# A change to a kernel

A Trainium2 kernel in raw Bass. Each change is traced through the code before it is run; then its result is given, and at the end why.

## The inputs

From the reference program:

~~~python
kernel_name = 'mk_xattn_seq_d1_seqx_r4_a8b0ba'
_drawn_inputs = setup_inputs
def setup_inputs(seed: int=0):
    np.random.seed(seed)
    _w = jnp.asarray
    def _rec_inputs():
        import jax
        import jax.numpy as jnp
        _rk = jax.random.key(seed)
        x = -0.0003929 + 0.9999 * jax.random.normal(jax.random.fold_in(_rk, 1), (1, 2048, 256), jnp.float32)
        _lenS = 2048 - jax.random.randint(jax.random.fold_in(_rk, 7), (1,), 0, max(1, 2048 // 4) + 1, jnp.int32)
        _lenS2 = 1601 - jax.random.randint(jax.random.fold_in(_rk, 8), (1,), 0, max(1, 1601 // 4) + 1, jnp.int32)
        _ctx_1024P = jax.random.normal(jax.random.fold_in(_rk, 11), (1, 16, 256), jnp.float32)
        _ctx_1024c = jax.random.dirichlet(jax.random.fold_in(_rk, 511), 0.3 * jnp.ones((16,), jnp.float32), (1, 1601))
        _ctx_1024t = jnp.einsum('bsk,bkd->bsd', _ctx_1024c, _ctx_1024P)
        _ctx_1024t = _ctx_1024t * jax.lax.rsqrt(jnp.mean(jnp.square(_ctx_1024t)) + 1e-12) * 0.953939
        ctx_1024 = 0.000227908 + 0.99994 * (_ctx_1024t + 0.3 * jax.random.normal(jax.random.fold_in(_rk, 611), (1, 1601, 256), jnp.float32))
        itok_BxS_0_255 = jax.random.randint(jax.random.fold_in(_rk, 12), (1, 2048), 0, 64, jnp.int32)
        return (x, ctx_1024, itok_BxS_0_255)
    x, ctx_1024, itok_BxS_0_255 = _rec_inputs()
    def _L0_xattn_setup():
        import jax, jax.numpy as jnp
        import numpy as np
        import math
        EPS_RMS = 1.1920929e-07
        EPS_DEN = 1e-06
        def rmsnorm(x, gamma):
            ms = jnp.mean(x * x, axis=-1, keepdims=True)
            return x * jax.lax.rsqrt(ms + EPS_RMS) * gamma
        key = jax.random.key(seed)
        ks = jax.random.split(key, 8)
        B, T, K, D = (4, 1024, 64, 256)
        x_tokens = jax.random.normal(ks[0], (B, T, D), dtype=jnp.float32)
        ctx = jax.random.normal(ks[1], (B, K, D), dtype=jnp.float32)
        idx = jnp.sort(jax.random.randint(ks[2], (B, T), 0, K), axis=-1)
        s = 1.0 / math.sqrt(D)
        Wq = jax.random.normal(ks[3], (D, D), dtype=jnp.float32) * s
        Wk = jax.random.normal(ks[4], (D, D), dtype=jnp.float32) * s
        Wv = jax.random.normal(ks[5], (D, D), dtype=jnp.float32) * s
        Wo = jax.random.normal(ks[6], (D, D), dtype=jnp.float32) * s
        return {'x_tokens': x_tokens, 'ctx': ctx, 'ctx_index_per_token': idx, 'gamma_q': jnp.ones((D,), jnp.float32), 'gamma_kv': jnp.ones((D,), jnp.float32), 'Wq': Wq, 'Wk': Wk, 'Wv': Wv, 'Wo': Wo}
    _L0_xattn_all = _L0_xattn_setup()
    _L0_xattn_in = {k: v for k, v in _L0_xattn_all.items() if k in ('gamma_q', 'gamma_kv', 'Wq', 'Wk', 'Wv', 'Wo')}
    del _L0_xattn_all
    return {'x': x, 'ctx_1024': ctx_1024, 'itok_BxS_0_255': itok_BxS_0_255, 'L0_xattn_gamma_q': _L0_xattn_in['gamma_q'], 'L0_xattn_gamma_kv': _L0_xattn_in['gamma_kv'], 'L0_xattn_Wq': _L0_xattn_in['Wq'], 'L0_xattn_Wk': _L0_xattn_in['Wk'], 'L0_xattn_Wv': _L0_xattn_in['Wv'], 'L0_xattn_Wo': _L0_xattn_in['Wo']}
def setup_inputs(seed=0):
    import zlib
    import numpy as np
    out = dict(_drawn_inputs(seed))
    spreads = {'L0_xattn_gamma_q': (1.0, 0.2), 'L0_xattn_gamma_kv': (1.0, 0.2)}
    factors = {}
    for name, (base, spread) in spreads.items():
        noise = np.random.default_rng([zlib.crc32(name.encode()), seed]).standard_normal(out[name].shape)
        drawn = base * np.exp(spread * noise) if base else spread * noise
        out[name] = jnp.asarray(drawn.astype(out[name].dtype))
    for name, factor in factors.items():
        out[name] = (out[name] * factor).astype(out[name].dtype)
    return out
~~~

## The kernel

This version passes the check below. Parts that the changes do not touch are left out, as marked.

~~~python
from contextlib import ExitStack
import numpy as np
import concourse.bass as bass
from concourse import mybir
F32 = mybir.dt.float32
F32R = mybir.dt.float32r
I32 = mybir.dt.int32
ALU = mybir.AluOpType
ACT = mybir.ActivationFunctionType
AX_X = mybir.AxisListType.X
P = 128
EPS_RMS = 1.1920929e-07
EPS_DEN = 1e-06
HEADS = 16
NEIGHBOURS = 3
KEYS = 1601
HALF = P // 2
# ... lines 18 to 20 left out
def local_attention(nc, x, x_t, ctx, ctx_t, index_row, index_cols, wq_t, wkv_t, wo_t, y):
    T, D = x.shape
    HD = D // HEADS
    C = D // P
    PAIR = 2 * P
    PAIRS = T // PAIR
    LAST = PAIRS - 1
    ND = NEIGHBOURS * D
    G = 2 * ND
# ... lines 30 to 39 stand in the diff
        def sem(name):
            return stack.enter_context(nc.semaphore(name))
        wq = sb("wq", [P, C, D])
        wkv = sb("wkv", [P, C, 2 * D])
        wo = sb("wo", [P, C, D])
# ... lines 45 to 51 stand in the diff
        off_centre = sb("off_centre", [P, T // P])
# ... lines 53 to 69 stand in the diff
        bound = sb("bound", [P, T // P])
        onehot = sb("onehot", [P, T], F32R)
        q = sb("q", [P, 2, 2, D])
        prod = sb("prod", [P, G])
# ... lines 74 to 78 left out
        inverse = sb("inverse", [P, 2 * HEADS])
# ... lines 80 to 97 stand in the diff
        far_index = y_sb[:, 0, 1]
# ... lines 99 to 101 left out
        ps_k = stack.enter_context(nc.psum_tensor("ps_k", [P, G], F32))
# ... lines 103 to 111 stand in the diff
        in_v = sem("in_v")
        in_q = sem("in_q")
        in_o = sem("in_o")
        in_x_t = [sem(f"in_x_t_{part}") for part in range(X_T_PARTS)]
        in_x = [sem(f"in_x_{part}") for part in range(X_PARTS)]
        stored = sem("stored")
# ... lines 118 to 125 stand in the diff
        reach_part_turned = sem("reach_part_turned")
# ... lines 127 to 150 stand in the diff
        k_picked = sem("k_picked")
        v_picked = sem("v_picked")
        multiplied = sem("multiplied")
# ... lines 154 to 176 left out
        far_in = sem("far_in")
# ... lines 178 to 189 left out
        x_t_tiles = x_t.rearrange("(c p) t -> p c t", p=P)
# ... lines 191 to 197 stand in the diff
        BANK = 512
        last_t = [ps_v[:, a * BANK:a * BANK + D].rearrange("p (c t) -> p c t", c=C) for a in range(2)]
        last_y = [ps_v[:, 2 * BANK:2 * BANK + D], ps_k[:, 0:D]]
# ... lines 201 to 215 stand in the diff
        @block.sync
        def _(sp):
            def load_x_t(part):
                at = slice(X_T_CUTS[part] * PAIR, X_T_CUTS[part + 1] * PAIR)
                to = X_T_CUTS[part] % X_T_HELD * PAIR
                sp.dma_start(xt[:, :, to:to + at.stop - at.start], x_t_tiles[:, :, at]).then_inc(in_x_t[part], 16)
            def load_x(part):
                n = T // P // X_PARTS
                sp.dma_start(xs[:, part * n:(part + 1) * n], x_tiles[:, part * n:(part + 1) * n]).then_inc(in_x[part], 16)
# ... lines 225 to 239 stand in the diff
            load_x(2)
            load_x(3)
            sp.wait_ge(beyond_ready, 1)
# ... lines 243 to 251 stand in the diff
                store(p)
            sp.wait_ge(last_finished, 1)
            sp.dma_start(y_tiles[:, 2 * LAST - 2:2 * LAST], xs[:, 2 * LAST - 2:2 * LAST]).then_inc(stored, 16)
            for a in range(2):
                sp.wait_ge(last_finished, a + 2)
                n = 2 * LAST + a
                sp.dma_start(y_tiles[:, n], xs[:, n]).then_inc(stored, 16)
# ... lines 259 to 301 stand in the diff
                    wait_for(act, bound_ready, n)
                    nc.scalar.activation(x_sq[:], xs[:, n], ACT.Square, scale=SQUARE_SCALE,
                                         accum_out=bound[:, n:n + 1]).then_inc(bound_ready, 1)
            def copy_q(p):
                act.wait_ge(q_ready, p + 1)
                wait_for(act, multiplied, p - 1)
                nc.scalar.activation(q[:, p % 2], ps_qy[:], ACT.Copy).then_inc(q_copied, 1)
# ... lines 309 to 312 left out
            def copy_y(p):
# ... lines 314 to 318 left out
                nc.scalar.activation(y_buffer(p), ps_qy[:], ACT.Copy).then_inc(y_copied, 1)
            def weigh(p):
                act.wait_ge(scored, p + 1)
                wait_for(act, weighed, p)
                nc.scalar.activation(positive[:], score[:, p % 2], ACT.Relu).then_inc(clipped, 1)
# ... lines 324 to 332 stand in the diff
                    copy_y(p - 4)
                if p >= 3:
# ... lines 335 to 345 stand in the diff
            copy_turned(LAST - 4)
# ... lines 347 to 353 left out
            for a in range(2):
                act.wait_ge(last_turned, a + 1)
                nc.scalar.activation(o_t[:, LAST % 2, :, a * P:(a + 1) * P], last_t[a], ACT.Copy).then_inc(last_turned_copied, 1)
        @block.vector
# ... lines 358 to 395 stand in the diff
            nc.vector.tensor_reduce(reach_part[:], off_centre[:], AX_X, ALU.max,
                                    apply_absolute_value=True).then_inc(reach_part_ready, 1)
            take_mean(0)
            invert_norm(rescale, 0)
            dve.wait_ge(reach_part_turned, 1)
# ... lines 401 to 417 stand in the diff
                dve.wait_ge(far_cleared, 2)
                dve.wait_ge(far_key_ready, 1)
                dve.wait_ge(k_table["ready"], NEIGHBOURS)
# ... lines 421 to 434 stand in the diff
                                                ALU.mult).then_inc(far_alias_ready, 1)
                        dve.wait_ge(far_alias_ready, (b - 1) * PAIRS + p + 1)
                        nc.vector.scalar_tensor_tensor(out=far_index, in0=pair_index, scalar=KEYS + 1.0,
                                                       in1=far_alias, op0=ALU.min, op1=ALU.add).then_inc(far_index_ready, 1)
# ... lines 439 to 442 left out
                        for far, ps in ((far_k, ps_k), (far_v, ps_v)):
                            at = far[:, bass.ds(p, 1)].rearrange("p a g -> p (a g)")
                            nc.vector.tensor_tensor(at, at, ps[:], ALU.add).then_inc(far_added, 1)
                dve.wait_ge(far_added, 1 + 2 * PAIRS * (BLOCKS - 1))
            def join_far(p):
                with dve.If(is_beyond > 0):
# ... lines 449 to 452 left out
                    if p >= 2:
                        dve.wait_ge(v_picked, p - 1)
                        ps = values_bank(p - 2)
                        nc.vector.tensor_tensor(ps[:], ps[:], far_v[:, p - 2], ALU.add).then_inc(far_v_joined, 1)
                        dve.wait_ge(far_v_joined, p - 1)
            def multiply_keys(p):
                dve.wait_ge(k_picked, p + 1)
                dve.wait_ge(q_copied, p + 1)
                wait_for(dve, scored, p)
                nc.vector.tensor_tensor(prod[:].rearrange(by_pair, a=2, j=NEIGHBOURS),
# ... lines 463 to 468 stand in the diff
                nc.vector.tensor_reduce(score[:, p % 2], prod[:].rearrange("p (n d) -> p n d", d=HD), AX_X,
                                        ALU.add).then_inc(scored, 1)
# ... lines 471 to 494 left out
            def weigh_values(p, first=0, end=2):
# ... lines 496 to 498 left out
                at, n = slice(first * ND, end * ND), (end - first) * NH // 2
                return nc.vector.tensor_tensor(wv[:, p % 2, at].rearrange("p (n d) -> p n d", d=HD),
                                               values_bank(p)[:, at].rearrange("p (n d) -> p n d", d=HD),
                                               weight_n[:, p % 2, first * NH // 2:end * NH // 2].unsqueeze(2).to_broadcast([P, n, HD]),
# ... lines 503 to 509 stand in the diff
                    weigh_values(p - 2).then_inc(v_weighed, 1)
# ... lines 511 to 542 left out
            for a in range(2):
                dve.wait_ge(last_y_ready, a + 1)
                n = 2 * LAST + a
                nc.vector.tensor_tensor(xs[:, n], xs[:, n], last_y[a], ALU.add).then_inc(last_finished, 1)
        @block.gpsimd
# ... lines 548 to 585 stand in the diff
                w = wv[:, p % 2].rearrange(by_pair, a=2, j=NEIGHBOURS)
                nc.gpsimd.tensor_tensor(part[:], w[:, :, 0], w[:, :, 1], ALU.add).then_inc(half_summed, 1)
                pool.wait_ge(half_summed, p + 1)
                wait_for(pool, turned, p - 1)
                nc.gpsimd.tensor_tensor(o[:, p % 2], part[:], w[:, :, 2], ALU.add).then_inc(summed, 1)
            def normalise(p):
                pool.wait_ge(inverted, p + 1)
                wait_for(pool, v_weighed, p - 1)
                nc.gpsimd.tensor_tensor(weight_n[:, p % 2].rearrange("p (a j h) -> p a j h", a=2, j=NEIGHBOURS),
                                        weight[:, p % 2].rearrange("p (a j h) -> p a j h", a=2, j=NEIGHBOURS),
                                        inverse[:].rearrange("p (a h) -> p a h", a=2).unsqueeze(2).to_broadcast([P, 2, NEIGHBOURS, HEADS]),
                                        ALU.mult).then_inc(normalised, 1)
            def add_x(p):
# ... lines 599 to 605 stand in the diff
                    normalise(p + 1)
# ... lines 607 to 617 left out
            nc.gpsimd.tensor_tensor(part[:, 1], w[:, 1, 0], w[:, 1, 1], ALU.add).then_inc(half_summed, 1)
            pool.wait_ge(half_summed, LAST + 1)
            nc.gpsimd.tensor_tensor(o[:, (LAST - 1) % 2, 1], part[:, 1], w[:, 1, 2], ALU.add).then_inc(summed, 1)
            for p in (LAST - 4, LAST - 3, LAST - 2):
# ... lines 622 to 668 stand in the diff
                    pe.wait_ge(multiplied, PAIRS)
                else:
                    wait_for(pe, v_weighed, p)
                pick(values_bank(p), onehot[:, p * PAIR:(p + 1) * PAIR], table, 1).then_inc(v_picked, 1)
            def turn(p):
                pe.wait_ge(summed, p + 1)
                wait_for(pe, turned_copied, p)
                for a in range(2):
                    for c in range(C):
                        last = nc.tensor.transpose(ps_t[:, c, a * P:(a + 1) * P], o[:, p % 2, a, c * P:(c + 1) * P], ident[:])
                last.then_inc(turned, 1)
            def project_out_tile(p, a, to):
                for c in range(C):
                    last = nc.tensor.matmul(to, o_t[:, p % 2, c, a * P:(a + 1) * P], wo[:, c],
                                            start=c == 0, stop=c == C - 1)
                return last
            def project_out(p):
# ... lines 686 to 690 left out
                for a in range(2):
                    last = project_out_tile(p, a, ps_qy[:, a])
                last.then_inc(y_ready, 1)
            pe.wait_ge(ones_ready, 1)
            for _ in range(WARM_UPS):
                nc.tensor.matmul(ps_v[:, 0:P], ones[:], ones[:], start=True, stop=True)
            sum_context(0)
            pe.wait_ge(reach_part_ready, 1)
# ... lines 699 to 717 stand in the diff
                        pe.wait_ge(far_added, ((b - 1) * PAIRS + p) * 2 + 1)
                        pick(ps_k, far_onehot, far_table, 0)
# ... lines 720 to 737 stand in the diff
                    pick_values(p - 1)
# ... lines 739 to 749 left out
            def turn_last(a):
                pe.wait_ge(last_summed, a + 1)
                for c in range(C):
                    last = nc.tensor.transpose(last_t[a][:, c], o[:, LAST % 2, a, c * P:(c + 1) * P], ident[:])
# ... lines 754 to 793 left out
~~~

## The check

Each version is built for the chip and then run in the instruction-level simulator with its race detector on. The run must end, and the outputs must be finite and agree with the reference within bounds. A version can fail by a data race, a semaphore race, a deadlock, NaN or inf, wrong values, a read of memory that it has not written, or a refusal by the build. The simulator fills memory that was never written with NaN and refuses most reads of bytes that still belong to an earlier tile.

## Change 1, to the kernel above

~~~diff
--- before.py
+++ after.py
@@ -30,10 +30,11 @@
     NH = 2 * NEIGHBOURS * HEADS
     BOUND = EPS_DEN * HD
     SQUARE_SCALE = (BOUND / D) ** 0.5
+    ROW = HALF + 2
     X_T_PARTS = 5
     X_T_HELD = 6
     X_PARTS = 4
-    EARLY = 2 * PAIR
+    EARLY = 4 * PAIR
     with ExitStack() as stack:
         def sb(name, shape, dt=F32):
             return stack.enter_context(nc.sbuf_tensor(name, shape, dt))
@@ -45,7 +46,6 @@
         ident = sb("ident", [P, P])
         ones_root = sb("ones_root", [P, 1])
         ones = sb("ones", [P, P])
-        half_ident = sb("half_ident", [P, HALF])
         index_all = sb("index_all", [P, T], I32)
         index_part = sb("index_part", [P, T // P], I32)
         key = sb("key", [P, 1])
@@ -53,17 +53,16 @@
         reach_part = sb("reach_part", [P, 1])
         reach_max = sb("reach_max", [1, 1])
         beyond = sb("beyond", [1, 1], I32)
-        gammas_cx_t = sb("gammas_cx_t", [P, C, 2 + HALF + 2])
+        gammas_cx_t = sb("gammas_cx_t", [P, C, 2 + ROW])
         gq, gkv, cx_t = gammas_cx_t[:, :, 0:1], gammas_cx_t[:, :, 1:2], gammas_cx_t[:, :, 2:]
-        cx_sq = sb("cx_sq", [P, C, HALF + 2])
-        sums = sb("sums", [P, NEIGHBOURS])
+        cx_sq = sb("cx_sq", [P, C, ROW])
+        cx_g = sb("cx_g", [P, C, ROW])
         table = sb("table", [P, 2, ND], F32R)
-        mean_4th = sb("mean_4th", [P, NEIGHBOURS])
-        half_root = sb("half_root", [P, NEIGHBOURS])
-        half_root_inv = sb("half_root_inv", [P, NEIGHBOURS])
-        ratio = sb("ratio", [P, NEIGHBOURS])
-        root = sb("root", [P, NEIGHBOURS])
-        rescale = sb("rescale", [P, NEIGHBOURS])
+        mean_4th = sb("mean_4th", [ROW, 1])
+        half_root = sb("half_root", [ROW, 1])
+        double = sb("double", [ROW, 1])
+        double_inv = sb("double_inv", [ROW, 1])
+        rescale = sb("rescale", [ROW, 1])
         xs = sb("xs", [P, T // P, D])
         xt = sb("xt", [P, C, X_T_HELD * PAIR])
         x_sq = sb("x_sq", [P, D])
@@ -80,18 +79,17 @@
         weight_n = sb("weight_n", [P, 2, NH])
         wv = sb("wv", [P, 2, G])
         part = sb("part", [P, 2, D])
-        last_part = sb("last_part", [P, 2, D])
         o = sb("o", [P, 2, 2, D])
         o_t = sb("o_t", [P, 2, C, PAIR])
         y_sb = sb("y_sb", [P, 2, 2, D])
-        scaled_v = wv[:, 1, 0:ND]
-        by_column = "p (c j a v) -> p c j a v"
-        cx_tg = o_t[:].rearrange("p a c t -> p (a c t)")[:, 0:C * NEIGHBOURS * P].rearrange(by_column, c=C, j=NEIGHBOURS, a=2)
-        own_sums = y_sb[:, 1].rearrange("p a d -> p (a d)")[:, 0:NEIGHBOURS * HALF].rearrange("p (j v) -> p j v", j=NEIGHBOURS)
-        far_cx_t = sb("far_cx_t", [P, C, HALF + 2])
-        far_cx_tg = prod[:, 0:C * NEIGHBOURS * P].rearrange(by_column, c=C, j=NEIGHBOURS, a=2)
+        shift = sb("shift", [ROW, 2, NEIGHBOURS, P], F32R)
+        last_part = prod[:, 0:2 * D].rearrange("p (a d) -> p a d", a=2)
+        scaled_v = wv[0:ROW, 1, 0:D]
+        rows = onehot[0:ROW, T - 2 * D:T].rearrange("p (s d) -> p s d", s=2)
+        far_cx_t = sb("far_cx_t", [P, C, ROW])
+        far_cx_g = prod[:, 0:C * ROW].rearrange("p (c v) -> p c v", c=C)
         far_table = sb("far_table", [P, 2, ND], F32R)
-        far_rescale = sb("far_rescale", [P, NEIGHBOURS])
+        far_rescale = sb("far_rescale", [ROW, 1])
         far_key = sb("far_key", [P, 1])
         far_onehot = sb("far_onehot", [P, PAIR], F32R)
         far_alias = y_sb[:, 0, 0]
@@ -103,9 +101,11 @@
         ps_v = stack.enter_context(nc.psum_tensor("ps_v", [P, G], F32))
         ps_qy = stack.enter_context(nc.psum_tensor("ps_qy", [P, 2, D], F32))
         ps_t = stack.enter_context(nc.psum_tensor("ps_t", [P, C, PAIR], F32))
-        key_sums = ps_t[:, 0, 0:HALF + 2]
+        key_sums = ps_t[0:ROW, 1, 0:1]
+        centre = (ps_k[0:ROW, 0:D], ps_t[0:ROW, 0])
         in_index_part = sem("in_index_part")
-        in_cx_t = sem("in_cx_t")
+        in_cx_t = [sem(f"in_cx_t_{c}") for c in range(C)]
+        in_index_first = sem("in_index_first")
         in_index = sem("in_index")
         in_index_rest = sem("in_index_rest")
         in_k = sem("in_k")
@@ -118,8 +118,8 @@
         ones_ready = sem("ones_ready")
         ident_zero = sem("ident_zero")
         ident_ready = sem("ident_ready")
-        half_zero = sem("half_zero")
-        half_ident_ready = sem("half_ident_ready")
+        shift_zero = sem("shift_zero")
+        shift_ready = sem("shift_ready")
         key_ready = sem("key_ready")
         off_centre_ready = sem("off_centre_ready")
         reach_part_ready = sem("reach_part_ready")
@@ -127,24 +127,27 @@
         max_ready = sem("max_ready")
         beyond_ready = sem("beyond_ready")
         wq_ready = sem("wq_ready")
-        cx_tg_ready = sem("cx_tg_ready")
+        cx_g_ready = sem("cx_g_ready")
         cx_squared = sem("cx_squared")
         cx_summed = sem("cx_summed")
-        own_sums_ready = sem("own_sums_ready")
-        sums_ready = sem("sums_ready")
         mean_ready = sem("mean_ready")
         half_root_ready = sem("half_root_ready")
-        half_root_inv_ready = sem("half_root_inv_ready")
-        ratio_ready = sem("ratio_ready")
-        root_ready = sem("root_ready")
+        double_ready = sem("double_ready")
+        double_inv_ready = sem("double_inv_ready")
         rescale_ready = sem("rescale_ready")
-        k_table = dict(projected=sem("k_projected"), rounded=sem("k_rounded"), ready=sem("k_table_ready"))
+        k_table = dict(projected=sem("k_projected"), rounded=sem("k_rounded"), split=sem("k_split"),
+                       shifted=sem("k_shifted"), ready=sem("k_table_ready"))
         scaled_v_ready = sem("scaled_v_ready")
-        v_table = dict(projected=sem("v_projected"), rounded=sem("v_rounded"), ready=sem("v_table_ready"))
-        far_v_table = dict(projected=sem("far_v_projected"), rounded=sem("far_v_rounded"),
-                           ready=sem("far_v_table_ready"))
+        v_table = dict(projected=sem("v_projected"), rounded=sem("v_rounded"), split=sem("v_split"),
+                       shifted=sem("v_shifted"), ready=sem("v_table_ready"))
+        far_v_table = dict(projected=sem("far_v_projected"), rounded=sem("far_v_rounded"), split=sem("far_v_split"),
+                           shifted=sem("far_v_shifted"), ready=sem("far_v_table_ready"))
         onehot_ready = sem("onehot_ready")
         onehot_rest_ready = sem("onehot_rest_ready")
+        first_q_ready = sem("first_q_ready")
+        first_q_copied = sem("first_q_copied")
+        first_k_picked = sem("first_k_picked")
+        first_multiplied = sem("first_multiplied")
         q_ready = sem("q_ready")
         q_copied = sem("q_copied")
         bound_ready = sem("bound_ready")
@@ -191,7 +194,7 @@
         ctx_t_tiles = ctx_t.rearrange("(c p) k -> p c k", p=P)
         wkv_t_tiles = wkv_t.rearrange("(c p) n -> p c n", p=P)
         FAR_LOADS = 16
-        WARM_UPS = 5
+        WARM_UPS = 7
         def wait_for(eng, semaphore, value):
             if not isinstance(value, int) or value > 0:
                 eng.wait_ge(semaphore, value)
@@ -201,15 +204,9 @@
         by_pair = "p (a j d) -> p a j d"
         X_T_CUTS = (0, 1, 2, 4, 6, 8)
         X_T_OF = [part for part in range(X_T_PARTS) for _ in range(X_T_CUTS[part], X_T_CUTS[part + 1])]
-        def key_sums_around():
-            first = key_sums[:, 0:HALF]
-            return bass.AP(tensor=first.tensor, offset=first.offset, ap=[first.ap[0], [1, NEIGHBOURS], [1, HALF]])
-        def around_indices(columns, c):
-            first = columns[:, c, 0:HALF]
-            return bass.AP(tensor=first.tensor, offset=first.offset,
-                           ap=[first.ap[0], [1, NEIGHBOURS], [0, 2], [1, HALF]])
         def y_buffer(p):
             return q[:, (LAST - 1) % 2] if p == LAST - 2 else y_sb[:, p % 2]
+        shifted = [ps_v[:, j * BANK:j * BANK + D] for j in range(NEIGHBOURS)]
         turned_reach = ps_v[0:1, 2 * BANK:2 * BANK + P]
         def values_bank(p):
             return ps_k if p == LAST else ps_v
@@ -225,15 +222,16 @@
             def store(p):
                 sp.wait_ge(finished, p + 1)
                 sp.dma_start(y_tiles[:, 2 * p:2 * p + 2], xs[:, 2 * p:2 * p + 2]).then_inc(stored, 16)
+            sp.dma_start(gammas_cx_t[:, 1], ctx_t_tiles[:, 1, 0:2 + ROW]).then_inc(in_cx_t[1], 16)
             sp.dma_start(wkv[:, :, 0:D], wkv_t_tiles[:, :, 0:D]).then_inc(in_k, 16)
             sp.dma_start(wq[:], wq_t.rearrange("(c p) n -> p c n", p=P)).then_inc(in_q, 16)
             load_x_t(0)
-            sp.dma_start(index_all[:, 0:EARLY], index_row[:, 0:EARLY].broadcast_to([P, EARLY])).then_inc(in_index, 16)
+            sp.dma_start(index_all[:, PAIR:EARLY], index_row[:, PAIR:EARLY].broadcast_to([P, EARLY - PAIR])).then_inc(in_index, 16)
             load_x_t(1)
             sp.dma_start(wkv[:, :, D:2 * D], wkv_t_tiles[:, :, D:2 * D]).then_inc(in_v, 16)
             load_x(0)
+            load_x_t(2)
             sp.dma_start(index_all[:, EARLY:T], index_row[:, EARLY:T].broadcast_to([P, T - EARLY])).then_inc(in_index_rest, 16)
-            load_x_t(2)
             load_x(1)
             sp.dma_start(wo[:], wo_t.rearrange("(c p) n -> p c n", p=P)).then_inc(in_o, 16)
             load_x_t(3)
@@ -243,9 +241,9 @@
             is_beyond = sp.value_load(beyond[0:1, 0:1], min_val=0, max_val=1)
             with sp.If(is_beyond > 0):
                 with sp.Fori(1, BLOCKS) as b:
-                    sp.wait_ge(cx_tg_ready, b * C)
+                    sp.wait_ge(cx_g_ready, b * C)
                     sp.wait_ge(cx_squared, b)
-                    sp.dma_start(far_cx_t[:], ctx_t_tiles[:, :, bass.ds(b * HALF + 2, HALF + 2)]).then_inc(far_in, 16)
+                    sp.dma_start(far_cx_t[:], ctx_t_tiles[:, :, bass.ds(b * HALF + 2, ROW)]).then_inc(far_in, 16)
             sp.wait_ge(q_ready, 2)
             load_x_t(4)
             for p in range(LAST - 1):
@@ -259,43 +257,48 @@
             sp.wait_ge(stored, 16 * (PAIRS + 1))
         @block.scalar
         def _(act):
-            act.dma_start(gammas_cx_t[:], ctx_t_tiles[:, :, 0:2 + HALF + 2]).then_inc(in_cx_t, 16)
+            act.dma_start(gammas_cx_t[:, 0], ctx_t_tiles[:, 0, 0:2 + ROW]).then_inc(in_cx_t[0], 16)
             act.dma_start(index_part[:], index_cols).then_inc(in_index_part, 16)
+            act.dma_start(index_all[:, 0:PAIR], index_row[:, 0:PAIR].broadcast_to([P, PAIR])).then_inc(in_index_first, 16)
             def scale_context(to, columns):
                 for c in range(1, C, 2):
-                    nc.scalar.activation(to[:, c], around_indices(columns, c), ACT.Copy,
-                                         scale=gkv[:, c]).then_inc(cx_tg_ready, 1)
+                    nc.scalar.activation(to[:, c], columns[:, c], ACT.Copy, scale=gkv[:, c]).then_inc(cx_g_ready, 1)
             def square_context(columns, n):
                 wait_for(act, cx_summed, n)
                 nc.scalar.activation(cx_sq[:], columns, ACT.Square).then_inc(cx_squared, 1)
             def row_roots(n):
                 act.wait_ge(mean_ready, n + 1)
                 nc.scalar.activation(half_root[:], mean_4th[:], ACT.Sqrt).then_inc(half_root_ready, 1)
-            def round_table(to, kv, scale, steps, n):
-                ps = (ps_k, ps_v)[kv]
-                for j in range(NEIGHBOURS):
-                    act.wait_ge(steps["projected"], n * 2 + j // 2 + 1)
-                    nc.scalar.activation(to[:, kv, j * D:(j + 1) * D], ps[:, j * D:(j + 1) * D], ACT.Copy,
-                                         scale=scale[:, j:j + 1]).then_inc(steps["rounded"], 1)
+            def round_rows(kv, scale, steps, n):
+                act.wait_ge(steps["projected"], n + 1)
+                nc.scalar.activation(rows[:, 0], centre[kv], ACT.Copy, scale=scale[:]).then_inc(steps["rounded"], 1)
+            def fill_table(to, kv, steps, n, count):
+                for j in range(count):
+                    act.wait_ge(steps["shifted"], n * NEIGHBOURS + j + 1)
+                    nc.scalar.activation(to[:, kv, j * D:(j + 1) * D], shifted[j], ACT.Copy).then_inc(steps["ready"], 1)
             act.wait_ge(ones_ready, 1)
             nc.scalar.activation(ones_root[:], ones[:, 0:1], ACT.Sqrt)
-            act.wait_ge(in_cx_t, 16)
+            for c in range(C):
+                act.wait_ge(in_cx_t[c], 16)
             square_context(cx_t, 0)
-            scale_context(cx_tg, cx_t)
+            scale_context(cx_g, cx_t)
             row_roots(0)
             act.wait_ge(rescale_ready, 1)
-            round_table(table, 0, rescale, k_table, 0)
+            round_rows(0, rescale, k_table, 0)
             act.wait_ge(beyond_ready, 1)
             is_beyond = act.value_load(beyond[0:1, 0:1], min_val=0, max_val=1)
+            fill_table(table, 0, k_table, 0, 2)
             with act.If(is_beyond > 0):
                 with act.Fori(1, BLOCKS) as b:
                     act.wait_ge(far_in, b * FAR_LOADS)
                     square_context(far_cx_t[:], b)
-                    scale_context(far_cx_tg, far_cx_t)
+                    scale_context(far_cx_g, far_cx_t)
                     row_roots(b)
                     act.wait_ge(rescale_ready, b + 1)
-                    round_table(far_table, 0, far_rescale, k_table, b)
-                    round_table(far_table, 1, far_rescale, far_v_table, b - 1)
+                    round_rows(0, far_rescale, k_table, b)
+                    fill_table(far_table, 0, k_table, b, 2)
+                    round_rows(1, far_rescale, far_v_table, b - 1)
+                    fill_table(far_table, 1, far_v_table, b - 1, 2)
             def squares(p):
                 act.wait_ge(in_x[p * X_PARTS // PAIRS], 16)
                 for n in (2 * p, 2 * p + 1):
@@ -324,9 +327,14 @@
                 act.wait_ge(clipped, p + 1)
                 wait_for(act, normalised, p - 1)
                 nc.scalar.activation(weight[:, p % 2], positive[:], ACT.Square).then_inc(weighed, 1)
-            copy_q(0)
+            act.wait_ge(first_q_ready, 1)
+            nc.scalar.activation(q[:, 0, 0], ps_qy[:, 0], ACT.Copy).then_inc(first_q_copied, 1)
+            act.wait_ge(q_ready, 1)
+            nc.scalar.activation(q[:, 0, 1], ps_qy[:, 1], ACT.Copy).then_inc(q_copied, 1)
             squares(0)
             copy_q(1)
+            round_rows(1, rescale, v_table, 0)
+            nc.scalar.activation(scaled_v, centre[1], ACT.Copy, scale=rescale[:]).then_inc(scaled_v_ready, 1)
             squares(1)
             for p in range(LAST - 1):
                 if p >= 4:
@@ -335,11 +343,7 @@
                     copy_turned(p - 3)
                 weigh(p)
                 if p == 0:
-                    round_table(table, 1, rescale, v_table, 0)
-                    for j in range(NEIGHBOURS):
-                        at = slice(j * D, (j + 1) * D)
-                        nc.scalar.activation(scaled_v[HALF:P, at], ps_v[HALF:P, at], ACT.Copy,
-                                             scale=rescale[HALF:P, j:j + 1]).then_inc(scaled_v_ready, 1)
+                    fill_table(table, 1, v_table, 0, NEIGHBOURS)
                 copy_q(p + 2)
                 squares(p + 2)
             copy_y(LAST - 5)
@@ -358,38 +362,29 @@
         def _(dve):
             def scale_context(to, columns):
                 for c in range(0, C, 2):
-                    nc.vector.tensor_scalar(to[:, c], around_indices(columns, c), gkv[:, c], None,
-                                            ALU.mult).then_inc(cx_tg_ready, 1)
+                    nc.vector.tensor_scalar(to[:, c], columns[:, c], gkv[:, c], None, ALU.mult).then_inc(cx_g_ready, 1)
             def take_mean(n):
                 dve.wait_ge(cx_summed, n + 1)
-                if isinstance(n, int):
-                    dve.wait_ge(half_ident_ready, 1)
-                nc.vector.tensor_tensor(own_sums, key_sums_around(),
-                                        half_ident[:].unsqueeze(1).to_broadcast([P, NEIGHBOURS, HALF]),
-                                        ALU.mult).then_inc(own_sums_ready, 1)
-                dve.wait_ge(own_sums_ready, n + 1)
-                nc.vector.tensor_reduce(sums[:], own_sums, AX_X, ALU.add).then_inc(sums_ready, 1)
-                dve.wait_ge(sums_ready, n + 1)
-                nc.vector.tensor_scalar(mean_4th[:], sums[:], 0.25 / D, 0.25 * EPS_RMS, ALU.mult, ALU.add).then_inc(mean_ready, 1)
+                nc.vector.tensor_scalar(mean_4th[:], key_sums, 0.25 / D, 0.25 * EPS_RMS, ALU.mult, ALU.add).then_inc(mean_ready, 1)
             def invert_norm(to, n):
                 dve.wait_ge(half_root_ready, n + 1)
-                nc.vector.reciprocal(half_root_inv[:], half_root[:]).then_inc(half_root_inv_ready, 1)
-                dve.wait_ge(half_root_inv_ready, n + 1)
-                nc.vector.tensor_tensor(ratio[:], mean_4th[:], half_root_inv[:], ALU.mult).then_inc(ratio_ready, 1)
-                dve.wait_ge(ratio_ready, n + 1)
-                nc.vector.tensor_tensor(root[:], half_root[:], ratio[:], ALU.add).then_inc(root_ready, 1)
-                dve.wait_ge(root_ready, n + 1)
-                nc.vector.reciprocal(to[:], root[:]).then_inc(rescale_ready, 1)
-            def fill_table(to, kv, scale, steps, n):
-                ps = (ps_k, ps_v)[kv]
-                for j in range(NEIGHBOURS):
-                    at = slice(j * D, (j + 1) * D)
-                    dve.wait_ge(steps["rounded"], n * NEIGHBOURS + min(j // 2 * 2 + 2, NEIGHBOURS))
-                    nc.vector.scalar_tensor_tensor(out=to[HALF:P, kv, at], in0=ps[HALF:P, at],
-                                                   scalar=scale[HALF:P, j:j + 1], in1=to[HALF:P, kv, at].bitcast(F32),
-                                                   op0=ALU.mult, op1=ALU.subtract).then_inc(steps["ready"], 1)
-            dve.wait_ge(in_cx_t, 16)
-            scale_context(cx_tg, cx_t)
+                nc.vector.scalar_tensor_tensor(out=double[:], in0=half_root[:], scalar=half_root[:], in1=mean_4th[:],
+                                               op0=ALU.mult, op1=ALU.add).then_inc(double_ready, 1)
+                dve.wait_ge(double_ready, n + 1)
+                nc.vector.reciprocal(double_inv[:], double[:]).then_inc(double_inv_ready, 1)
+                dve.wait_ge(double_inv_ready, n + 1)
+                nc.vector.tensor_tensor(to[:], double_inv[:], half_root[:], ALU.mult).then_inc(rescale_ready, 1)
+            def split_rows(kv, scale, steps, n):
+                dve.wait_ge(steps["rounded"], n + 1)
+                nc.vector.scalar_tensor_tensor(out=rows[:, 1], in0=centre[kv], scalar=scale[:],
+                                               in1=rows[:, 0].bitcast(F32), op0=ALU.mult,
+                                               op1=ALU.subtract).then_inc(steps["split"], 1)
+            def fill_table(to, kv, steps, n):
+                dve.wait_ge(steps["shifted"], (n + 1) * NEIGHBOURS)
+                nc.vector.tensor_copy(to[:, kv, 2 * D:3 * D], shifted[2]).then_inc(steps["ready"], 1)
+            nc.vector.memset(shift[:], 0.0).then_inc(shift_zero, 1)
+            dve.wait_ge(in_cx_t[0], 16)
+            scale_context(cx_g, cx_t)
             dve.wait_ge(in_index_part, 16)
             nc.vector.tensor_scalar(off_centre[:], index_part[:], -(HALF - 1) / 2, None, ALU.add).then_inc(off_centre_ready, 1)
             dve.wait_ge(off_centre_ready, 1)
@@ -401,17 +396,19 @@
             nc.vector.tensor_reduce(reach_max[:], turned_reach, AX_X, ALU.max).then_inc(max_ready, 1)
             dve.wait_ge(max_ready, 1)
             nc.vector.tensor_scalar(beyond[:], reach_max[:], float(HALF // 2), None, ALU.is_gt).then_inc(beyond_ready, 1)
-            dve.wait_ge(beyond_ready, 1)
-            is_beyond = dve.value_load(beyond[0:1, 0:1], min_val=0, max_val=1)
             dve.wait_ge(key_ready, 2)
-            dve.wait_ge(in_index, 16)
+            dve.wait_ge(in_index_first, 16)
             nc.vector.tensor_scalar(onehot[:, 0:PAIR], index_all[:, 0:PAIR], key[:, 0:1], None,
                                     ALU.is_equal).then_inc(onehot_ready, 1)
             dve.wait_ge(rescale_ready, 1)
-            fill_table(table, 0, rescale, k_table, 0)
+            split_rows(0, rescale, k_table, 0)
+            dve.wait_ge(beyond_ready, 1)
+            is_beyond = dve.value_load(beyond[0:1, 0:1], min_val=0, max_val=1)
+            fill_table(table, 0, k_table, 0)
             with dve.If(is_beyond > 0):
                 dve.wait_ge(in_index_rest, 16)
                 dve.wait_ge(in_index, 16)
+                dve.wait_ge(in_index_first, 16)
                 nc.vector.memset(far_k[:], 0.0).then_inc(far_cleared, 1)
                 nc.vector.memset(far_v[:], 0.0).then_inc(far_cleared, 1)
                 nc.vector.tensor_copy(far_key[:], key[:]).then_inc(far_key_ready, 1)
@@ -421,14 +418,16 @@
                 nc.vector.memset(far_start[:], 0.0).then_inc(far_added, 1)
                 with dve.Fori(1, BLOCKS) as b:
                     dve.wait_ge(far_in, b * FAR_LOADS)
-                    scale_context(far_cx_tg, far_cx_t)
+                    scale_context(far_cx_g, far_cx_t)
                     nc.vector.tensor_scalar(far_key[:], far_key[:], float(HALF), None, ALU.add).then_inc(far_key_ready, 1)
                     dve.wait_ge(far_key_ready, b + 1)
                     take_mean(b)
                     invert_norm(far_rescale, b)
                     dve.wait_ge(rescale_ready, b + 1)
-                    fill_table(far_table, 0, far_rescale, k_table, b)
-                    fill_table(far_table, 1, far_rescale, far_v_table, b - 1)
+                    split_rows(0, far_rescale, k_table, b)
+                    fill_table(far_table, 0, k_table, b)
+                    split_rows(1, far_rescale, far_v_table, b - 1)
+                    fill_table(far_table, 1, far_v_table, b - 1)
                     with dve.Fori(0, PAIRS) as p:
                         pair_index = index_all[:, bass.ds(p * PAIR, PAIR)]
                         nc.vector.tensor_scalar(far_alias, pair_index, -1.0, ALIAS + 1.0, ALU.is_equal,
@@ -463,6 +462,11 @@
                                         ps_k[:].rearrange(by_pair, a=2, j=NEIGHBOURS),
                                         q[:, p % 2].unsqueeze(2).to_broadcast([P, 2, NEIGHBOURS, D]),
                                         ALU.mult).then_inc(multiplied, 1)
+            def multiply_first(a):
+                at = slice(a * ND, (a + 1) * ND)
+                return nc.vector.tensor_tensor(prod[:, at].rearrange("p (j d) -> p j d", j=NEIGHBOURS),
+                                               ps_k[:, at].rearrange("p (j d) -> p j d", j=NEIGHBOURS),
+                                               q[:, 0, a].unsqueeze(1).to_broadcast([P, NEIGHBOURS, D]), ALU.mult)
             def sum_heads(p):
                 dve.wait_ge(multiplied, p + 1)
                 wait_for(dve, clipped, p - 1)
@@ -503,7 +507,16 @@
                                                ALU.mult)
             for p in range(PAIRS):
                 join_far(p)
-                multiply_keys(p)
+                if p == 0:
+                    dve.wait_ge(first_k_picked, 1)
+                    dve.wait_ge(first_q_copied, 1)
+                    multiply_first(0).then_inc(first_multiplied, 1)
+                    dve.wait_ge(k_picked, 1)
+                    dve.wait_ge(q_copied, 1)
+                    multiply_first(1).then_inc(multiplied, 1)
+                    dve.wait_ge(first_multiplied, 1)
+                else:
+                    multiply_keys(p)
                 if p >= 1:
                     sum_weights(p - 1)
                 if p == LAST:
@@ -548,38 +561,39 @@
         def _(pool):
             nc.gpsimd.memset(ones[:], 1.0).then_inc(ones_ready, 1)
             nc.gpsimd.memset(ident[:], 0.0).then_inc(ident_zero, 1)
-            nc.gpsimd.memset(half_ident[:], 0.0).then_inc(half_zero, 1)
             pool.wait_ge(ident_zero, 1)
             nc.gpsimd.affine_select(out=ident[:], in_=ident[:], compare_op=ALU.not_equal, fill=1.0, base=0,
                                     pattern=[[-1, P]], channel_multiplier=1).then_inc(ident_ready, 1)
-            for a in range(2):
-                pool.wait_ge(half_zero, a + 1)
-                nc.gpsimd.affine_select(out=half_ident[:], in_=half_ident[:], compare_op=ALU.not_equal, fill=1.0,
-                                        base=-a * HALF, pattern=[[-1, HALF]],
-                                        channel_multiplier=1).then_inc((half_zero, half_ident_ready)[a], 1)
-            pool.wait_ge(half_ident_ready, 1)
+            pool.wait_ge(shift_zero, 1)
+            for s in range(2):
+                at = shift[0:ROW, s, :, s * HALF:(s + 1) * HALF]
+                nc.gpsimd.affine_select(out=at, in_=at, compare_op=ALU.not_equal, fill=1.0, base=0,
+                                        pattern=[[-1, NEIGHBOURS], [-1, HALF]],
+                                        channel_multiplier=1).then_inc(shift_ready, 1)
+            pool.wait_ge(shift_ready, 2)
             nc.gpsimd.iota(key[0:HALF], [[0, 1]], base=0, channel_multiplier=1,
                            allow_small_or_imprecise_dtypes=True).then_inc(key_ready, 1)
             pool.wait_ge(key_ready, 1)
             nc.gpsimd.iota(key[HALF:P], [[0, 1]], base=0, channel_multiplier=1,
                            allow_small_or_imprecise_dtypes=True).then_inc(key_ready, 1)
             pool.wait_ge(key_ready, 2)
-            pool.wait_ge(in_cx_t, 16)
+            for c in range(C):
+                pool.wait_ge(in_cx_t[c], 16)
             pool.wait_ge(in_q, 16)
             for c in range(C):
                 nc.gpsimd.tensor_scalar(wq[:, c], wq[:, c], gq[:, c], 1.0, ALU.mult, ALU.mult).then_inc(wq_ready, 1)
             pool.wait_ge(in_index, 16)
-            nc.gpsimd.tensor_scalar(onehot[:, PAIR:EARLY], index_all[:, PAIR:EARLY], key[:, 0:1], None,
-                                    ALU.is_equal).then_inc(onehot_rest_ready, 1)
+            for at in (slice(PAIR, 2 * PAIR), slice(2 * PAIR, EARLY)):
+                nc.gpsimd.tensor_scalar(onehot[:, at], index_all[:, at], key[:, 0:1], None,
+                                        ALU.is_equal).then_inc(onehot_rest_ready, 1)
+            pool.wait_ge(onehot_rest_ready, 2)
+            pool.wait_ge(v_table["rounded"], 1)
+            pool.wait_ge(scaled_v_ready, 1)
+            nc.gpsimd.tensor_tensor(rows[:, 1], scaled_v, rows[:, 0].bitcast(F32), ALU.subtract).then_inc(v_table["split"], 1)
+            pool.wait_ge(v_table["shifted"], NEIGHBOURS)
             pool.wait_ge(in_index_rest, 16)
             nc.gpsimd.tensor_scalar(onehot[:, EARLY:T], index_all[:, EARLY:T], key[:, 0:1], None,
                                     ALU.is_equal).then_inc(onehot_rest_ready, 1)
-            pool.wait_ge(onehot_rest_ready, 2)
-            for j in range(NEIGHBOURS):
-                at = slice(j * D, (j + 1) * D)
-                pool.wait_ge(scaled_v_ready, j + 1)
-                nc.gpsimd.tensor_tensor(table[HALF:P, 1, at], scaled_v[HALF:P, at],
-                                        table[HALF:P, 1, at].bitcast(F32), ALU.subtract).then_inc(v_table["ready"], 1)
             def sum_neighbours(p):
                 pool.wait_ge(v_weighed, p + 1)
                 wait_for(pool, summed, p)
@@ -599,7 +613,6 @@
                 pool.wait_ge(y_copied, p + 1)
                 nc.gpsimd.tensor_tensor(xs[:, 2 * p:2 * p + 2], xs[:, 2 * p:2 * p + 2], y_buffer(p),
                                         ALU.add).then_inc(finished, 1)
-            pool.wait_ge(v_table["ready"], NEIGHBOURS)
             normalise(0)
             for p in range(LAST - 1):
                 if p + 1 < LAST - 1:
@@ -622,47 +635,49 @@
                 add_x(p)
         @block.tensor
         def _(pe):
-            def project_context(columns, kv, steps):
-                ps = (ps_k, ps_v)[kv]
+            def project_rows(columns, kv, steps):
+                for c in range(C):
+                    last = nc.tensor.matmul(centre[kv], columns[:, c], wkv[:, c, kv * D:(kv + 1) * D],
+                                            start=c == 0, stop=c == C - 1)
+                last.then_inc(steps["projected"], 1)
+            def shift_rows(kv, steps, n):
+                pe.wait_ge(steps["rounded"], n + 1)
+                pe.wait_ge(steps["split"], n + 1)
                 for j in range(NEIGHBOURS):
-                    for c in range(C):
-                        rows = columns[:, c, j].rearrange("p a v -> p (a v)")
-                        last = nc.tensor.matmul(ps[:, j * D:(j + 1) * D], rows, wkv[:, c, kv * D:(kv + 1) * D],
-                                                start=c == 0, stop=c == C - 1)
-                    if j > 0:
-                        last.then_inc(steps["projected"], 1)
+                    for s in range(2):
+                        last = nc.tensor.matmul(shifted[j], shift[0:ROW, s, j], rows[:, s], start=s == 0, stop=s == 1)
+                    last.then_inc(steps["shifted"], 1)
             def sum_context(n):
                 pe.wait_ge(cx_squared, n + 1)
                 for c in range(C):
-                    last = nc.tensor.matmul(key_sums, ones[:], cx_sq[:, c], start=c == 0, stop=c == C - 1)
+                    last = nc.tensor.matmul(key_sums, cx_sq[:, c], ones[:, 0:1], start=c == 0, stop=c == C - 1)
                 last.then_inc(cx_summed, 1)
-            def pick(ps, onehots, rows, kv):
-                for a in range(2):
-                    at = a * ND
-                    while at < (a + 1) * ND:
-                        end = min((a + 1) * ND, (at // BANK + 1) * BANK)
-                        last = nc.tensor.matmul(ps[:, at:end], onehots[:, a * P:(a + 1) * P],
-                                                rows[:, kv, at - a * ND:end - a * ND], start=True, stop=True)
-                        at = end
+            def pick_tile(ps, onehots, rows_of, kv, a):
+                at = a * ND
+                while at < (a + 1) * ND:
+                    end = min((a + 1) * ND, (at // BANK + 1) * BANK)
+                    last = nc.tensor.matmul(ps[:, at:end], onehots[:, a * P:(a + 1) * P],
+                                            rows_of[:, kv, at - a * ND:end - a * ND], start=True, stop=True)
+                    at = end
+                return last
+            def pick(ps, onehots, rows_of, kv):
+                pick_tile(ps, onehots, rows_of, kv, 0)
+                return pick_tile(ps, onehots, rows_of, kv, 1)
+            def project_q_tile(p, a):
+                at = p % X_T_HELD * PAIR
+                for c in range(C):
+                    last = nc.tensor.matmul(ps_qy[:, a], xt[:, c, at + a * P:at + (a + 1) * P], wq[:, c],
+                                            start=c == 0, stop=c == C - 1)
                 return last
             def project_q(p):
                 pe.wait_ge(in_x_t[X_T_OF[p]], 16)
-                if p == 0:
-                    pe.wait_ge(wq_ready, C)
-                wait_for(pe, q_copied, p)
+                pe.wait_ge(q_copied, p)
                 wait_for(pe, y_copied, p - 5)
-                at = p % X_T_HELD * PAIR
-                for a in range(2):
-                    for c in range(C):
-                        last = nc.tensor.matmul(ps_qy[:, a], xt[:, c, at + a * P:at + (a + 1) * P], wq[:, c],
-                                                start=c == 0, stop=c == C - 1)
-                last.then_inc(q_ready, 1)
+                project_q_tile(p, 0)
+                project_q_tile(p, 1).then_inc(q_ready, 1)
             def pick_keys(p):
-                if p == 0:
-                    pe.wait_ge(onehot_ready, 1)
-                else:
-                    pe.wait_ge(onehot_rest_ready, 1 if p * PAIR < EARLY else 2)
-                wait_for(pe, multiplied, p)
+                pe.wait_ge(onehot_rest_ready, 1 if p < 2 else 2 if p * PAIR < EARLY else 3)
+                pe.wait_ge(multiplied, p)
                 pick(ps_k, onehot[:, p * PAIR:(p + 1) * PAIR], table, 0).then_inc(k_picked, 1)
             def pick_values(p):
                 if p == LAST:
@@ -699,19 +714,28 @@
             pe.wait_ge(ident_ready, 1)
             nc.tensor.transpose(turned_reach, reach_part[:], ident[:]).then_inc(reach_part_turned, 1)
             pe.wait_ge(in_k, 16)
-            pe.wait_ge(cx_tg_ready, C)
-            project_context(cx_tg, 0, k_table)
-            project_q(0)
+            pe.wait_ge(cx_g_ready, C)
+            project_rows(cx_g, 0, k_table)
             pe.wait_ge(beyond_ready, 1)
             is_beyond = pe.value_load(beyond[0:1, 0:1], min_val=0, max_val=1)
+            pe.wait_ge(shift_ready, 2)
+            pe.wait_ge(max_ready, 1)
+            shift_rows(0, k_table, 0)
+            pe.wait_ge(in_x_t[X_T_OF[0]], 16)
+            pe.wait_ge(wq_ready, C)
+            project_q_tile(0, 0).then_inc(first_q_ready, 1)
             with pe.If(is_beyond > 0):
                 pe.wait_ge(in_v, 16)
                 with pe.Fori(1, BLOCKS) as b:
                     pe.wait_ge(far_added, (b - 1) * (2 * PAIRS) + 1)
+                    pe.wait_ge(k_table["ready"], b * NEIGHBOURS)
                     sum_context(b)
-                    pe.wait_ge(cx_tg_ready, (b + 1) * C)
-                    project_context(far_cx_tg, 0, k_table)
-                    project_context(far_cx_tg, 1, far_v_table)
+                    pe.wait_ge(cx_g_ready, (b + 1) * C)
+                    project_rows(far_cx_g, 0, k_table)
+                    shift_rows(0, k_table, b)
+                    project_rows(far_cx_g, 1, far_v_table)
+                    pe.wait_ge(k_table["ready"], (b + 1) * NEIGHBOURS)
+                    shift_rows(1, far_v_table, b - 1)
                     with pe.Fori(0, PAIRS) as p:
                         pe.wait_ge(far_v_table["ready"], b * NEIGHBOURS)
                         pe.wait_ge(far_onehot_ready, (b - 1) * PAIRS + p + 1)
@@ -720,18 +744,22 @@
                         pick(ps_v, far_onehot, far_table, 1).then_inc(far_picked, 1)
                 pe.wait_ge(far_added, 1 + 2 * PAIRS * (BLOCKS - 1))
             pe.wait_ge(k_table["ready"], NEIGHBOURS)
-            pick_keys(0)
+            pe.wait_ge(onehot_ready, 1)
+            pick_tile(ps_k, onehot, table, 0, 0).then_inc(first_k_picked, 1)
+            project_q_tile(0, 1).then_inc(q_ready, 1)
+            pick_tile(ps_k, onehot, table, 0, 1).then_inc(k_picked, 1)
             project_q(1)
+            pe.wait_ge(in_v, 16)
+            project_rows(cx_g, 1, v_table)
             for p in range(LAST - 1):
                 if p >= 4:
                     project_out(p - 4)
                 pick_keys(p + 1)
-                if p == 0:
-                    pe.wait_ge(in_v, 16)
-                    project_context(cx_tg, 1, v_table)
                 if p >= 3:
                     turn(p - 3)
                 project_q(p + 2)
+                if p == 0:
+                    shift_rows(1, v_table, 0)
                 if p == 1:
                     pe.wait_ge(v_table["ready"], NEIGHBOURS)
                 if p >= 1:
~~~

### Trace

1. Diff in order.
- Constants: `ROW` = 66, `EARLY` = 1024, `WARM_UPS` = 7. The `half_ident`, `sums`, `ratio` and `root` buffers go.
- Norm buffers become `[ROW, 1]`. New buffers: `cx_g`, `double`, `double_inv`, `shift` [66,2,3,128] F32R.
- Aliases: `rows` over `onehot` columns 1536:2048, `scaled_v` over `wv[0:66,1,0:256]`, `last_part` and `far_cx_g` over `prod`.
- PSUM: `key_sums` and `centre[1]` in `ps_t`, `centre[0]` in `ps_k`, `shifted[j]` at column 0 of each `ps_v` bank.
- Semaphores: `in_cx_t[c]`, `in_index_first`, `split`, `shifted`, `first_q_ready`, `first_q_copied`, `first_k_picked`, `first_multiplied`.
- SP and ACT: context load split by c, index load split in three, `load_x_t(2)` earlier.
- ACT: `round_rows`, `fill_table`; pair 0's q copied in two halves; v rounding earlier.
- DVE: shorter norm, `split_rows`, a one-slice `fill_table`, `multiply_first` for pair 0.
- Pool: shift selects, v split, onehot in three pieces.
- PE: `project_rows`, `shift_rows`, `pick_tile`, `project_q_tile`; pair 0 interleaved tile by tile.

2. Does the shift matrix give the old table? `affine_select` fills 1 where v' - j - v = 0, in output columns s*64+v. Rows s=0 (high part) land on partitions 0..63, and s=1 (low part) on 64..127, each with context row v+j. v' reaches 63+2 = 65 < 66. The zeros come from DVE before `pool.wait_ge(shift_zero, 1)`, and PE waits `shift_ready` 2. The layout is right.

3. Norm: h = sqrt(ms/4), double = h*h + m4, about 2h², and h/double = 1/(2h) = 1/sqrt(ms). The `double_ready` and `double_inv_ready` waits stand between dependent DVE instructions. The value is right. `key_sums` is [66,1] from `cx_sq` as stationary operand against `ones[:, 0:1]`: sums per context row.

4. Context loads: DVE waits only `in_cx_t[0]`, yet its loop `range(0, C, 2)` touches c=0 alone, with `gkv[:, 0]`. ACT and Pool wait both. PE waits `cx_g_ready` C = 2, both increments. Nothing is read early.

5. Can `rows` be overwritten while in use? The k rows are read by all six shift matmuls. ACT's v rounding comes after `act.wait_ge(first_q_ready, 1)`, whose increment is on a PE matmul behind those six; the Trainium skill's TensorE page says matmuls complete in program order. Pool writes `rows[:, 1]` only after v `rounded`. Pool's onehot piece 1024:2048, which covers `rows`, waits `v_table["shifted"]` 3. PE issues the v shift at p=0 and first needs that piece in `pick_keys(4)`, so neither a race nor a cycle appears.

6. `shifted` and `turned_reach`: the latter lies in `ps_v` bank 2, where `shifted[2]` goes. `pe.wait_ge(max_ready, 1)` puts DVE's read first. ACT reads banks 0 and 1 after shifted 1 and 2, with PE already past each bank; DVE reads bank 2 after 3. Before the v shift reuses `ps_v`, PE has met `k_table["ready"]` 3. `pick_values(0)` follows `v_table["ready"]` 3.

7. `ps_t` is one bank (2*256*4 = 2048 bytes) and holds both `key_sums` and `centre[1]`. The v projection trails the k shift, which waits `rounded`, which follows the mean, so DVE's read is over. Far loop: PE waits `k_table["ready"]` b*3 and `far_added`; for b=1 these are 3 and 1, for b=2 they are 6 and 17. `shift_rows(1, ...)` waits (b+1)*3. Those reuses close.

8. Now pair 0's q. `ps_qy` is [P, 2, 256] fp32, 2048 bytes, so both halves are one bank. PE does `project_q_tile(0, 0).then_inc(first_q_ready, 1)`, later waits `k_table["ready"]` 3 and `onehot_ready` 1, issues the two matmuls of `pick_tile(..., 0)`, then `project_q_tile(0, 1)` into `ps_qy[:, 1]`. ACT, after its last `fill_table` copy, waits `first_q_ready` and reads `ps_qy[:, 0]`. Does PE wait for that read? The only increment after it that can come before PE's second-half write is `first_q_copied`, and the only printed waiter for that one is DVE. PE's earlier waits count table copies, which precede the q copy on ACT. So ACT's read and PE's second-half write have no order in either direction.

9. Disjoint columns do not excuse it: the Trainium skill's PSUM page gives a collision for TensorE writing and ScalarE reading one bank × quadrant at the same time, even at disjoint columns. Both cover all four quadrants. The overlap is near in time as well: ACT's copy comes right behind its last `fill_table` copy, while PE has two pick matmuls to do.

10. Same question for keys. `pick_tile(ps_k, onehot, table, 0, 0)` writes columns 0:768, bank 0 and the first half of bank 1, and increments `first_k_picked`. `multiply_first(0)` on DVE reads `ps_k[:, 0:768]` after that and `first_q_copied`. PE goes on, with no wait, to `project_q_tile(0, 1)` and `pick_tile(..., 1)`, which writes 768:1024 of bank 1. No `first_multiplied` wait exists on PE; only DVE has one. This is a second unordered pair on one bank, here a DVE read against a PE write.

11. Does the rest of pair 0 close? `project_q(1)` waits `q_copied` 1, and `pick_keys(1)` waits `multiplied` 1. On DVE the second half waits `k_picked` and `q_copied`, and the reduce follows `first_multiplied` and `multiplied`. Values would be right if the banks were left out of account.

12. `last_part` now lies over `prod`; its uses are left out, so that is not judged. `scaled_v` in `wv[:, 1]` is read by Pool ahead of `normalise(0)`; the waits inside `weigh_values` are left out. Legality: `memset` and `affine_select` on an F32R tile are new forms; the Trainium skill does not say they are barred.

13. Weighing: tables, norms, row reuse and counts hold, and no deadlock is visible. Two places break bank ordering, the first being ACT's copy of `ps_qy[:, 0]` against PE's `project_q_tile(0, 1)`, then `multiply_first(0)` against `pick_tile(..., 1)` in bank 1 of `ps_k`. Missing waits are present on every schedule. The forecast is a data race reported as a PSUM bank conflict in pair 0; a bank check finer than the bank would be the main way to pass.

Verdict before the run: it fails with a data race (chance of passing: 14 in 100).

### Result

The version was refused by the build.

~~~text
AssertionError: memset: ap has dtype dt.float32r, which MEMSET cannot write (the compiler back end fails NEFF generation with NCC_IXCG864, an ISA check); memset a float32 bitcast of the access pattern instead, ap.bitcast(dt.float32), which fills it with the constant's float32 bits (a float32r matmul truncates the low 12 mantissa bits of whatever the tile holds)
  line 819, in kernel: local_attention(nc, y=y, **args)
  line 361, in local_attention: @block.vector
  line 385, in _: nc.vector.memset(shift[:], 0.0).then_inc(shift_zero, 1)
~~~

## Trying a fix

The build stops in the DVE program at `nc.vector.memset(shift[:], 0.0)`: the change allocates `shift` as F32R, and the message bars MEMSET from writing float32r. The memset has to write a float32 view of the same bytes. The two Pool `affine_select` calls use that F32R tile too, and likely meet the same restriction, so their `at` takes the same view. Zeros and ones are exact in either type, so `shift` itself stays F32R for the matmuls. The build stopped before any run, so the bank faults of steps 8 to 10 remain. PE needs `first_q_copied` before the second half of `ps_qy`, and `first_multiplied` before writing bank 1 of `ps_k` again. Waits at these two writes order both pairs and keep the tile-by-tile start of pair 0.

~~~diff
--- before.py
+++ after.py
@@ -383,5 +383,5 @@
                 dve.wait_ge(steps["shifted"], (n + 1) * NEIGHBOURS)
                 nc.vector.tensor_copy(to[:, kv, 2 * D:3 * D], shifted[2]).then_inc(steps["ready"], 1)
-            nc.vector.memset(shift[:], 0.0).then_inc(shift_zero, 1)
+            nc.vector.memset(shift[:].bitcast(F32), 0.0).then_inc(shift_zero, 1)
             dve.wait_ge(in_cx_t[0], 16)
             scale_context(cx_g, cx_t)
@@ -567,5 +567,5 @@
             pool.wait_ge(shift_zero, 1)
             for s in range(2):
-                at = shift[0:ROW, s, :, s * HALF:(s + 1) * HALF]
+                at = shift[0:ROW, s, :, s * HALF:(s + 1) * HALF].bitcast(F32)
                 nc.gpsimd.affine_select(out=at, in_=at, compare_op=ALU.not_equal, fill=1.0, base=0,
                                         pattern=[[-1, NEIGHBOURS], [-1, HALF]],
@@ -747,5 +747,7 @@
             pe.wait_ge(onehot_ready, 1)
             pick_tile(ps_k, onehot, table, 0, 0).then_inc(first_k_picked, 1)
+            pe.wait_ge(first_q_copied, 1)
             project_q_tile(0, 1).then_inc(q_ready, 1)
+            pe.wait_ge(first_multiplied, 1)
             pick_tile(ps_k, onehot, table, 0, 1).then_inc(k_picked, 1)
             project_q(1)
~~~

Both writers of `shift` now use float32 views of unchanged bytes, so the refused form is gone. With `is_beyond` 0, ACT's first copy needs only `first_q_ready`, and DVE's first product needs only that copy and `first_k_picked`; all are issued before the new PE waits, so no cycle forms there. Each count is 1 and has one increment. The main remaining risks are another build rule on the new forms, such as the two-level `affine_select` pattern, and a hazard resting on left-out lines around `prod` or `wv`. Chance of passing: 72 in 100.

The patched version was refused by the build.

~~~text
DOES NOT COMPILE: [INTERNAL_ERROR] [NCC_INLA001] Unhandled exception with message: === BIR verification failed ===
Reason: Instruction output is consumed by FP32r matmult I-888 but is not rounded to FP32r
Instruction: I-757
Opcode: TensorScalarAffineSelect
Instruction Source: (TensorScalarAffineSelect: I-757)Source Kernel "kernel:"File "kernel.py",line 570
Output index: 0
Argument AP:
Access Pattern: [[768,66],[128,3],[1,64]]
Offset: 0
Memory Location: {shift}@SB<0,120032>(66x3072)#Internal DebugInfo: <shift||[66, 2, 3, 128]>
~~~

### A second try, on top of the first

The first try's memset view was accepted, but its view in `affine_select` fell short: it gives a float32 output where the matmul wants rounded FP32r. The new message names I-757, a TensorScalarAffineSelect writing `shift`, pattern [[768,66],[128,3],[1,64]] at offset 0. That is the select for s=0: 66 partitions, NEIGHBOURS blocks 128 apart, HALF columns. Its output feeds FP32r matmul I-888, one of `shift_rows`. The exact ones do not count, since the build goes by the writer's output type. The select should therefore work in a float32 tile and an arithmetic instruction write all of `shift` as F32R, as Pool's `tensor_scalar` already does for `onehot`. The first 768 columns of `prod` hold that tile: the printed writers of `prod` come only after the k shift, which waits for the rounded matrix.

~~~diff
--- before.py
+++ after.py
@@ -84,4 +84,5 @@
         y_sb = sb("y_sb", [P, 2, 2, D])
         shift = sb("shift", [ROW, 2, NEIGHBOURS, P], F32R)
+        shift_plain = prod[0:ROW, 0:2 * NEIGHBOURS * P].rearrange("p (s j v) -> p s j v", s=2, j=NEIGHBOURS)
         last_part = prod[:, 0:2 * D].rearrange("p (a d) -> p a d", a=2)
         scaled_v = wv[0:ROW, 1, 0:D]
@@ -383,5 +384,5 @@
                 dve.wait_ge(steps["shifted"], (n + 1) * NEIGHBOURS)
                 nc.vector.tensor_copy(to[:, kv, 2 * D:3 * D], shifted[2]).then_inc(steps["ready"], 1)
-            nc.vector.memset(shift[:].bitcast(F32), 0.0).then_inc(shift_zero, 1)
+            nc.vector.memset(shift_plain, 0.0).then_inc(shift_zero, 1)
             dve.wait_ge(in_cx_t[0], 16)
             scale_context(cx_g, cx_t)
@@ -567,9 +568,11 @@
             pool.wait_ge(shift_zero, 1)
             for s in range(2):
-                at = shift[0:ROW, s, :, s * HALF:(s + 1) * HALF].bitcast(F32)
+                at = shift_plain[:, s, :, s * HALF:(s + 1) * HALF]
                 nc.gpsimd.affine_select(out=at, in_=at, compare_op=ALU.not_equal, fill=1.0, base=0,
                                         pattern=[[-1, NEIGHBOURS], [-1, HALF]],
                                         channel_multiplier=1).then_inc(shift_ready, 1)
             pool.wait_ge(shift_ready, 2)
+            nc.gpsimd.tensor_scalar(shift[:], shift_plain, 1.0, None, ALU.mult).then_inc(shift_ready, 1)
+            pool.wait_ge(shift_ready, 3)
             nc.gpsimd.iota(key[0:HALF], [[0, 1]], base=0, channel_multiplier=1,
                            allow_small_or_imprecise_dtypes=True).then_inc(key_ready, 1)
@@ -719,5 +722,5 @@
             pe.wait_ge(beyond_ready, 1)
             is_beyond = pe.value_load(beyond[0:1, 0:1], min_val=0, max_val=1)
-            pe.wait_ge(shift_ready, 2)
+            pe.wait_ge(shift_ready, 3)
             pe.wait_ge(max_ready, 1)
             shift_rows(0, k_table, 0)
~~~

`shift` now has one writer, a Pool multiply by 1.0 with F32R output, after both selects; PE waits for its count of 3. The later writes to `prod` on DVE and ACT follow `shifted` or `first_k_picked`, so they trail Pool's read, and no new space is taken. Zeros and ones stay exact. What remains is a similar rule for DVE's `tensor_copy` into `table`, or a hazard hidden so far because no version has run. Chance of passing: 76 in 100.

The patched version passed the check.

The patch cures the refusal; it was not run on a chip. `tensor_copy` into F32R also passed. The builder accepted the first try's memset view, but the verifier's message names only a select, and the last patch no longer memsets `shift`. The uses of `last_part`, which also lies over `prod`, are left out of print, so for them the staging in `prod` rests on the passing run alone. The PE waits on `first_q_copied` and `first_multiplied` give up two overlaps of pair 0 and were never tested alone, so the pass does not show that the check needs them. The first try altered the select, which the assertion had not named.

## Why change 1 failed

The deciding rule comes from the builder's assertion: a memset may not write through a float32r access pattern; the message names a float32 bitcast as the form to use instead. It is raised while the kernel is traced, ahead of any look at ordering. Before the change, the printed memsets whose tiles are declared in print, those of `ones`, `ident` and `half_ident`, all wrote float32 tiles.

The second refusal comes from the first patch, and its rule from the back end's verifier: a compute instruction such as this select, whose output an FP32r matmul consumes, has to round it to FP32r. In the change the selects wrote the float32r tile itself; the float32 view took that output type away.

On a chip. The build refuses this version, so no program exists and nothing reaches a chip.

The trace in hindsight. Step 12 had the place and passed over it: it calls `memset` and `affine_select` on an F32R tile "new forms" and leaves the matter there. The code before the change gave cause for doubt: every printed memset on a tile whose declaration is printed is on a float32 tile, while float32r tiles such as `onehot` and `table` are written by compute instructions. That contrast marks the form as untried, though the refusal itself is the builder's rule. Step 13 then left legality out of its ranking, although a build refusal comes before any race; its forecast of failure was right, but the data race it named was not what stopped this version.

Steps 8 to 10 name a second fault, which no run tested: the failing version never reached the simulator, and the patched version has a PE wait for each pair. By the bank rule cited in step 9, both pairs need an order. Step 11's count of waits holds.

To carry over. When a change adds a float32r tile, check the dtype of the access pattern that each writing instruction receives: a memset may not be given the float32r pattern itself (the message names a float32 bitcast instead), while a compute instruction that feeds a float32r matmul has to keep a float32r output. Treat an operand form with no precedent in the passing code as an open build risk and rank it ahead of races.
